# Three-slot staging of the early output rows in hop 0 of the GNN kernel: the vector engine's wait on the row loads

A Trainium2 kernel in raw Bass, reviewed for correctness before it was run.

## The reference

~~~python
import numpy as np
import jax
import jax.numpy as jnp
def _softmax(x, axis=-1):
    return jax.nn.softmax(x, axis=axis)
def _gelu(x):
    return jax.nn.gelu(x, approximate=True)
def _silu(x):
    return jax.nn.silu(x)
def _sigmoid(x):
    return jax.nn.sigmoid(x)
def _layernorm(x, axis=-1, eps=1e-05):
    m = jnp.mean(x, axis=axis, keepdims=True)
    v = jnp.var(x, axis=axis, keepdims=True)
    return (x - m) / jnp.sqrt(v + eps)
def _scatter_add(tgt, idx, src, axis=0):
    return tgt.at[idx].add(src)
def _segment_sum(src, seg, n):
    return jax.ops.segment_sum(src, seg, n)
kernel_name = 'mk_gnn_preln_d1_gnn_r32_e59da9'
def setup_inputs(seed: int=0):
    np.random.seed(seed)
    _w = jnp.asarray
    def _rec_inputs():
        import jax
        import jax.numpy as jnp
        _gk = jax.random.key(seed)
        x = -0.0003713 + 1 * jax.random.normal(jax.random.fold_in(_gk, 1), (50000, 128), jnp.float32)
        src = jax.random.randint(jax.random.fold_in(_gk, 2), (25000,), 0, 50000, jnp.int32)
        dst = jax.random.randint(jax.random.fold_in(_gk, 3), (25000,), 0, 50000, jnp.int32)
        _o = jnp.argsort(dst, stable=True)
        src = src[_o]
        dst = dst[_o]
        edge_type_64 = jax.random.randint(jax.random.fold_in(_gk, 12), (25000,), 0, 64, jnp.int32)
        return (x, src, dst, edge_type_64)
    x, src, dst, edge_type_64 = _rec_inputs()
    def _L0_gnn_setup():
        import jax, jax.numpy as jnp
        import numpy as np
        N_HOPS = 3
        N_ENTITIES = 3125
        EMB = 128
        N_EDGES = 18750
        N_REL = 64
        key = jax.random.key(seed)
        k1, k2, k3, k4, k5, k6 = jax.random.split(key, 6)
        entity_emb = jax.random.normal(k1, (N_ENTITIES, EMB), dtype=jnp.float32)
        edge_emb = jax.random.normal(k2, (N_REL, EMB), dtype=jnp.float32)
        q_w = jax.random.normal(k3, (EMB, EMB), dtype=jnp.float32) * (1.0 / np.sqrt(EMB))
        k_w = jax.random.normal(k4, (EMB, EMB), dtype=jnp.float32) * (1.0 / np.sqrt(EMB))
        edge_index = jax.random.randint(k5, (2, N_EDGES), 0, N_ENTITIES, dtype=jnp.int64)
        edge_type = jax.random.randint(k6, (N_EDGES,), 0, N_REL, dtype=jnp.int64)
        return {'entity_emb': entity_emb, 'edge_emb': edge_emb, 'q_w': q_w, 'k_w': k_w, 'edge_index': edge_index, 'edge_type': edge_type, 'mess_dropout': 0}
    _L0_gnn_all = _L0_gnn_setup()
    _L0_gnn_in = {k: v for k, v in _L0_gnn_all.items() if k in ('edge_emb', 'q_w', 'k_w')}
    del _L0_gnn_all
    return {'x': x, 'src': src, 'dst': dst, 'edge_type_64': edge_type_64, 'L0_gnn_edge_emb': _L0_gnn_in['edge_emb'], 'L0_gnn_q_w': _L0_gnn_in['q_w'], 'L0_gnn_k_w': _L0_gnn_in['k_w']}
def reference(x, src, dst, edge_type_64, L0_gnn_edge_emb, L0_gnn_q_w, L0_gnn_k_w):
    import jax
    import jax.numpy as jnp
    def _L0_gnn_ref(entity_emb, edge_emb, q_w, k_w, edge_index, edge_type, mess_dropout):
        import jax, jax.numpy as jnp
        import numpy as np
        N_HOPS = 3
        N_ENTITIES = 3125
        EMB = 128
        N_EDGES = 18750
        N_REL = 64
        head = edge_index[0]
        tail = edge_index[1]
        rel = edge_emb[edge_type]
        n = entity_emb.shape[0]
        agg = entity_emb
        out = jnp.zeros_like(entity_emb)
        for _ in range(N_HOPS):
            h = agg[head]
            t = agg[tail]
            left = h @ q_w
            right = jnp.tanh(rel * t @ k_w)
            att = jnp.sum(left * right, axis=1)
            seg_max = jax.ops.segment_max(att, head, num_segments=n)
            e = jnp.exp(att - seg_max[head])
            seg_sum = jax.ops.segment_sum(e, head, num_segments=n)
            w = e / seg_sum[head]
            msg = w[:, None] * rel * t
            summed = jax.ops.segment_sum(msg, head, num_segments=n)
            cnt = jax.ops.segment_sum(jnp.ones_like(att), head, num_segments=n)
            agg = summed / jnp.maximum(cnt, 1.0)[:, None]
            norm = jnp.linalg.norm(agg, axis=1, keepdims=True)
            agg = agg / jnp.maximum(norm, 1e-12)
            out = out + agg + entity_emb
        return out
    edge_index = jnp.stack([src, dst])
    h = jnp.maximum(_layernorm(x, axis=-1), 0.0)
    x = x + _L0_gnn_ref(h, L0_gnn_edge_emb, L0_gnn_q_w, L0_gnn_k_w, edge_index, edge_type_64, 0)
    return x
_drawn_inputs = setup_inputs
def setup_inputs(seed=0):
    import zlib
    import numpy as np
    out = dict(_drawn_inputs(seed))
    spreads = {}
    factors = {}
    for name, (base, spread) in spreads.items():
        noise = np.random.default_rng([zlib.crc32(name.encode()), seed]).standard_normal(out[name].shape)
        drawn = base * np.exp(spread * noise) if base else spread * noise
        out[name] = jnp.asarray(drawn.astype(out[name].dtype))
    for name, factor in factors.items():
        out[name] = (out[name] * factor).astype(out[name].dtype)
    return out
~~~

## The kernel before

This version deadlocked:

~~~text
DeadlockException: Deadlock detected!
simulate(): machine quiescent with 17 timeline(s) still parked — deadlock:
  core 0 I-102: parked on SemWait { wait: SyncWait { sync_type: semaphore, id: 133, ant_name: Some("s_oh"), wait_mode: sem_ge_imm, wait_value: Some(5), wait_reg: None }, receive_overhead_ns: 0 }
  core 0 I-14744: parked on SemWait { wait: SyncWait { sync_type: semaphore, id: 156, ant_name: Some("s_rtT"), wait_mode: sem_ge_imm, wait_value: Some(3), wait_reg: None }, receive_overhead_ns: 4 }
  core 0 I-1521: parked on SemWait { wait: SyncWait { sync_type: semaphore, id: 155, ant_name: Some("s_rt"), wait_mode: sem_ge_imm, wait_value: Some(3), wait_reg: None }, receive_overhead_ns: 8 }
  core 0 I-17900: parked on SemWait { wait: SyncWait { sync_type: semaphore, id: 155, ant_name: Some("s_rt"), wait_mode: sem_ge_imm, wait_value: Some(3), wait_reg: None }, receive_overhead_ns: 12 }
  core 0 I-7928: parked on SemWait { wait: SyncWait { sync_type: semaphore, id: 183, ant_name: Some("s_xe2"), wait_mode: sem_ge_imm, wait_value: Some(32), wait_reg: None }, receive_overhead_ns: 7 }
  core 0 I-7929: parked on DeviceAcquire { device: Engine { engine: DVE, component: WAIT_STAGE }, role: OTHER, parts: DeviceParts { mask: 65535, mode: 0 } }
  core 0 I-7930: parked on DeviceAcquire { device: Engine { engine: DVE, component: WAIT_STAGE }, role: OTHER, parts: DeviceParts { mask: 65535, mode: 0 } }
[cut]
~~~

Parts that the change does not touch are left out, as marked.

~~~python
from contextlib import ExitStack
import concourse.bass as bass
from concourse import mybir
F32 = mybir.dt.float32
I32 = mybir.dt.int32
U8 = mybir.dt.uint8
BF16 = mybir.dt.bfloat16
ALU = mybir.AluOpType
ACT = mybir.ActivationFunctionType
N, E, D, NREL = 50000, 25000, 128, 64
HOPS = 3
R = 125
NT = E // R
P = 128
NS = NT * P
Q = NT // 2
GT = 4
NG = NT // GT
NP = NG // 2
TS = 5
RS = 4
GH = NG // 2
NB = 5
LAG = NB + 1
DE = 16
NDE = 13
XE = 3
EROWS = P * DE
SC = 256
LOGN = 15
DC = 8
DROWS = P * DC
ZC = 1000
NZ = N * D // (P * ZC)
ND = -(-(N - NDE * EROWS) // DROWS)
BIG = 2.0e38
LOWEST = -1.0e38
EPS = 1e-5
PADKEY = 65536.0
NOSEG = 200.0
NTYPES_PAD = 64.0
LN_SUM, LN_DIF, LN_Q, LN_A, LN_Y, LN_RS, LN_NB = range(7)
LN_D2, LN_V, LN_VE = LN_A, LN_DIF, LN_Q
RSQRT_BITS = 1597463007.0
NPH = LOGN - 8
UNITS = [[g for g in (h + 2 * k, h + 2 * k + 1) if g < h + GH] for h in (0, GH) for k in range((GH + 1) // 2)]
NU = len(UNITS)
STEPS = [NU + 2, NG + 3, NG + 3]
SOFT_AT = [NU // 2 + 1, GH + 2, GH + 2]
PARTS = [34, 10, 10]
CARRY_AT = [SOFT_AT[h] + (h > 0) + -(-Q // PARTS[h]) + 1 for h in range(HOPS)]
# ... lines 52 to 72 left out
def gnn_kernel(nc, x, src, dst, etype, edge_emb, q_w, k_w, out):
    ctx = ExitStack()
    with ctx:
        def sb(name, shape, dt=F32):
            return ctx.enter_context(nc.sbuf_tensor(name, shape, dt))
        def sem(name):
            return ctx.enter_context(nc.semaphore(name))
        def dram(name, shape, dt=F32):
            return nc.dram_tensor(name, shape, dt, kind="Internal").ap()
# ... lines 82 to 124 left out
        G_, WGF, WGB, GN, GNEG, WGFN, WGBN, GNNEG = range(8)
# ... lines 126 to 150 left out
        C_M, C_Z, C_D, C_F, C_ZS, C_G = range(6)
# ... lines 152 to 173 left out
        LH, LT, LS, LL, LF, LB, LSP = range(7)
# ... lines 175 to 177 left out
        whrow = erow[:, 4, :]
        xe = [rt[:, Q + w * DE:Q + (w + 1) * DE, :] for w in range(XE)]
        he = rt[:, Q + XE * DE:Q + (XE + 1) * DE, :]
        zeros = thT[:, :, :].rearrange("p n f -> p (n f)")[:, 0:ZC]
        xd = [hr[:, w * DC:(w + 1) * DC, :] for w in range(2)]
# ... lines 183 to 186 left out
        ps = [ctx.enter_context(nc.psum_tensor(f"ps{i}", [P, GT, D], F32)) for i in range(8)]
        def bank(k):
            return ps[k][:, :, :].rearrange("p n f -> p (n f)")
        B_TR, B_KW, B_Z, B_REL, B_T, B_S = 0, 1, 2, 4, 5, 7
        S_LIN, S_ROW, S_CAR, S_W, S_FIX, S_COL = 0, 128, 328, 332, 200, 456
# ... lines 192 to 249 left out
        s_do = sem("s_do")
        s_xe = [sem(f"s_xe{u}") for u in range(XE)]
        s_oe = [sem(f"s_oe{u}") for u in range(XE)]
        s_he = sem("s_he")
        s_de = sem("s_de")
# ... lines 255 to 286 left out
        def _(sp):
# ... lines 288 to 314 left out
            def load_early(c):
                if c < NDE:
                    if c >= XE:
                        sp.wait_ge(s_oe[c % XE], 16 * (c // XE))
                    sp.dma_start(xe[c % XE], early_rows(x, c)).then_inc(s_xe[c % XE], 16)
            def store_early(c):
                sp.wait_ge(s_de, c + 1)
                sp.dma_start(early_rows(out, c), xe[c % XE]).then_inc(s_oe[c % XE], 16)
            load_early(0)
            sp.dma_start(segbc[:, :, :].rearrange("p n f -> p (n f)"),
# ... lines 325 to 426 left out
            for u in range(2):
                sp.wait_ge(s_od[u], 16 * len(range(u, ND, 2)))
            for u in range(XE):
                sp.wait_ge(s_oe[u], 16 * len(range(u, NDE, XE)))
        @block.gpsimd
        def _(pool):
            G = nc.gpsimd
# ... lines 434 to 459 left out
            for h in range(HOPS):
# ... lines 461 to 472 left out
                if h == HOPS - 1:
                    for u in range(2):
                        pool_wait(s_od[u], 16 * len(range(u, ND, 2)))
                    for u in range(XE):
                        pool_wait(s_oe[u], 16 * len(range(u, NDE, XE)))
                for g in range(NG):
                    pool_wait(s_ag, c0 + g + 1)
# ... lines 480 to 485 left out
        def _(dve):
            V = nc.vector
# ... lines 488 to 657 left out
            ch(V.tensor_copy(whrow, flags[:, NT:2 * NT]))
            ch.note(V.tensor_scalar(lx[LSP][:, 0, 0:R], cur[:, 0, :], keyc[:, :], None, ALU.is_equal))
            ch.note(V.tensor_copy(erow[:, GN, 0:NT - 1], erow[:, G_, 1:NT]))
            ch(V.memset(erow[:, GN, NT - 1:NT], 0.0))
            ch.note(V.tensor_tensor(erow[:, WGF, :], erow[:, G_, :], whrow, ALU.mult))
            ch(V.tensor_tensor(erow[:, WGB, :], erow[:, GN, :], whrow, ALU.mult))
            ch.note(V.tensor_copy(rows[:, 0:4, :], erow[:, 0:4, :]))
            ch(V.tensor_scalar(rows[:, 4:8, :], erow[:, 0:4, :], BIG, -BIG, ALU.mult, ALU.add))
            to_pe()
            ch.note(V.tensor_copy(lcol[:, :], bank(1)[:, 0:NT]))
            ch.note(V.tensor_copy(lidx[:, :], bank(1)[:, NT:2 * NT]))
            ch.note(V.tensor_copy(mfl[:, :, :].rearrange("p k n -> p (k n)"), bank(2)[:, 0:2 * NT]))
            ch.note(V.tensor_copy(bcg[:, 0:2, :].rearrange("p k n -> p (k n)"), bank(5)[:, 0:2 * NT]))
            ch.note(V.tensor_copy(bcg[:, 2, :], bank(6)[:, 0:NT]))
            ch(V.tensor_copy(spm[:, :], bank(3)[:, 0:Q]))
            def whole_segments(add, b, state):
                op0, op1 = (ALU.mult, ALU.add) if add else (ALU.add, ALU.max)
                GFt, GBt = (gf[:, b, :], gb[:, b, :]) if add else (gfn[:, b, :], gbn[:, b, :])
                half = slice(b * Q, (b + 1) * Q)
                rg, rgn, rwf, rwb = (rows[:, k, half] for k in ((G_, GN, WGF, WGB) if add else (GNEG, GNNEG, WGFN, WGBN)))
                none = 0.0 if add else LOWEST
                ch.note(V.tensor_copy(seg_xf[:, :], seg_x[:, :]))
                ch.note(V.tensor_copy(seg_xb[:, :], seg_x[:, :]))
                if b == 0:
                    ch.note(V.memset(rscan[0][:, 0:1], none))
                else:
                    ch.note(V.tensor_copy(rscan[0][:, 0:1], cell[:, state:state + 1]))
                ch.note(V.memset(rcar[1][:, Q - 1:Q], none))
                ch.note(V.tensor_tensor_scan(seg_f[:, :], GFt, seg_x[:, :], none, op0, op1))
                ch(V.tensor_tensor_scan(seg_b[:, ::-1], GBt[:, ::-1], seg_x[:, ::-1], none, op0, op1))
                to_pe()
                ch.note(V.tensor_tensor_scan(rscan[0][:, 1:Q + 1], rwf, row(0), rscan[0][:, 0:1], op0, op1))
                ch(V.tensor_tensor_scan(rscan[1][:, ::-1], rwb[:, ::-1], row(1)[:, ::-1], none, op0, op1))
                ch.note(V.tensor_tensor(rcar[0][:, :], rg, rscan[0][:, 0:Q], op0))
                ch(V.tensor_tensor(rcar[1][:, 0:Q - 1], rgn[:, 0:Q - 1], rscan[1][:, 1:Q], op0))
                to_pe()
                car = bank(B_S)[0:Q, S_CAR:S_CAR + 2]
                ch.note(V.tensor_tensor(seg_xf[:, 0:1], seg_x[:, 0:1], car[:, 0:1], op1))
                ch(V.tensor_tensor(seg_xb[:, R - 1:R], seg_x[:, R - 1:R], car[:, 1:2], op1))
                ch.note(V.tensor_tensor_scan(seg_f[:, :], GFt, seg_xf[:, :], none, op0, op1))
                ch(V.tensor_tensor_scan(seg_b[:, ::-1], GBt[:, ::-1], seg_xb[:, ::-1], none, op0, op1))
                ch(V.tensor_tensor(seg_f[:, :], seg_f[:, :], seg_b[:, :], op1))
                if add:
                    ch(V.tensor_tensor(seg_f[:, :], seg_f[:, :], seg_x[:, :], ALU.subtract))
            def to_columns(dest, b):
                to_pe()
                ch(V.tensor_copy(dest[:, b * Q:(b + 1) * Q], bank(B_S)[:, S_W:S_W + Q]))
            for b in range(2):
                ch(V.memset(seg_x[:, :], 1.0))
                whole_segments(True, b, C_Z)
                ch.note(V.tensor_copy(cell[:, C_Z:C_Z + 1], rscan[0][:, Q:Q + 1]))
                ch(V.tensor_scalar(seg_f[:, :], seg_f[:, :], 1.0, None, ALU.max))
                ch(V.reciprocal(wlin[:, 0:R], seg_f[:, :]))
                to_columns(invc, b)
            ch(V.tensor_scalar(invc[:, :], invc[:, :], 1.0, None, ALU.min))
            def softmax(h, b):
                dve.wait_ge(s_att, h * NG + (b + 1) * GH)
                if h > 0 and b == 0:
                    ch(V.tensor_tensor(att2, att2, att[:, 0:Q], ALU.subtract))
                    ch(V.tensor_tensor(att2, att2, spm[:, :], ALU.mult))
                    ch(V.tensor_tensor(att[:, 0:Q], att[:, 0:Q], att2, ALU.add))
                to_pe()
                ch(V.tensor_copy(seg_x[:, :], bank(B_S)[0:Q, S_LIN:S_LIN + R]))
                whole_segments(False, b, C_M)
                if b == 0:
                    ch.note(V.tensor_copy(cell[:, C_M:C_M + 1], rscan[0][:, Q:Q + 1]))
                else:
                    ch(V.tensor_tensor(cell[:, C_D:C_D + 1], cell[:, C_M:C_M + 1], seg_f[0:1, 0:1], ALU.subtract))
                    ch(V.tensor_scalar(cell[:, C_D:C_D + 1], cell[:, C_D:C_D + 1], 0.0, None, ALU.min))
                V.tensor_tensor(seg_x[:, :], seg_x[:, :], seg_f[:, :], ALU.subtract).then_inc(s_exp, 1)
                dve.wait_ge(s_expd, 2 * h + b + 1)
                if b == 1:
                    ch(V.tensor_tensor(cell[:, C_ZS:C_ZS + 1], cell[:, C_Z:C_Z + 1], cell[:, C_F:C_F + 1], ALU.mult))
                whole_segments(True, b, C_ZS)
                if b == 0:
                    ch.note(V.tensor_copy(cell[:, C_Z:C_Z + 1], rscan[0][:, Q:Q + 1]))
                ch(V.reciprocal(seg_f[:, :], seg_f[:, :]))
                if b == 1:
                    ch.note(V.tensor_tensor(cell[:, C_G:C_G + 1], cell[:, C_ZS:C_ZS + 1], seg_f[0:1, 0:1], ALU.mult))
                ch(V.tensor_tensor(wlin[:, 0:R], seg_x[:, :], seg_f[:, :], ALU.mult))
                to_columns(wcol, b)
                half = slice(b * Q, (b + 1) * Q)
                ch.note(V.tensor_tensor(wfl[:, :, 0], wcol[:, half], mfl[:, 0, half], ALU.mult))
                V.tensor_tensor(wfl[:, :, 1], wcol[:, half], mfl[:, 1, half], ALU.mult).then_inc(s_wf, 1)
            def carries(h, b):
                half = slice(b * Q, (b + 1) * Q)
                if b == 0:
                    ch(V.memset(scF[:, 0:1], 0.0))
                else:
                    ch(V.tensor_tensor(scF[:, 0:1], s_half[:, :], col(0), ALU.mult))
                dve.wait_ge(s_part, 2 * h + b + 1)
                part = bank(B_S)[:, 0:2 * Q].rearrange("p (n k) -> p k n", k=2)
                ch.note(V.tensor_tensor_scan(scF[:, 1:Q + 1], bcg[:, 0, half], part[:, 1, :], scF[:, 0:1], ALU.mult, ALU.add))
                ch.note(V.tensor_tensor_scan(scB[:, ::-1], bcg[:, 1, half][:, ::-1], part[:, 0, ::-1], 0.0, ALU.mult, ALU.add))
                ch(V.memset(cT[:, 1, Q - 1:Q], 0.0))
                if b == 0:
                    ch.note(V.tensor_copy(s_half[:, :], scF[:, Q:Q + 1]))
                ch.note(V.tensor_tensor(cT[:, 0, :], bcg[:, 2, half], scF[:, 0:Q], ALU.mult))
                ch(V.tensor_tensor(cT[:, 1, 0:Q - 1], bcg[:, 2, b * Q + 1:(b + 1) * Q], scB[:, 1:Q], ALU.mult))
                to_pe()
                if b == 0 and h > 0:
                    dve.wait_ge(s_cy[1], 32 * h)
                if b == 1:
                    dve.wait_ge(s_cy[0], 32 * (h + 1))
                V.tensor_copy(fxr[:, :, :].rearrange("p k f -> p (k f)"), bank(B_S)[0:Q, S_FIX:S_FIX + 2 * D]).then_inc(s_fix, 1)
            def weights(h, j):
                if h == 0 and j == 0:
                    dve.wait_ge(s_bc, 16)
                if j >= 2:
                    dve.wait_ge(s_T, h * NG + j - 1)
                for t in range(GT):
                    n = j * GT + t
                    ins = V.tensor_scalar(wr[:, (j % 2) * GT + t, :], segbc[:, n, :], lcol[:, n:n + 1], wcol[:, n:n + 1],
                                          ALU.is_equal, ALU.mult)
                ins.then_inc(s_w, 1)
            def norms(h, i):
                dve.wait_ge(s_nr, h * NG + NB * (i + 1))
                v, y, a, z = (nwt[:, k, :] for k in range(4))
                ch(V.tensor_scalar(v, ssq[:, i % 2, :], 1e-30, None, ALU.max))
                ch(V.tensor_scalar(y.bitcast(I32), v.bitcast(I32), -0.5, RSQRT_BITS, ALU.mult, ALU.add))
                for k in range(3):
                    ch(V.scalar_tensor_tensor(a, y, -0.5, y, ALU.mult, ALU.mult))
                    ch(V.tensor_tensor(a, a, v, ALU.mult))
                    ch(V.scalar_tensor_tensor(z, a, 1.5, y, ALU.add, ALU.mult))
                    y, z = z, y
                ch(V.scalar_tensor_tensor(nsc[:, :], y, 1e12, invc[:, i * NB * GT:(i + 1) * NB * GT], ALU.min, ALU.mult))
            def scale(h, j):
                u = j % NB
                if h < HOPS - 1:
                    V.tensor_tensor(rt[:, tiles(j), :], rt[:, tiles(j), :],
                                    nsc[:, u * GT:(u + 1) * GT].unsqueeze(2).to_broadcast([P, GT, D]), ALU.mult).then_inc(s_ag, 1)
                    return
                dve.wait_ge(s_fl[j % 2], 48 * (j // 2 + 1))
                for t in range(GT):
                    n = j * GT + t
                    ch.note(V.scalar_tensor_tensor(rt[:, n, :], rt[:, n, :], nsc[:, u * GT + t:u * GT + t + 1], base_in[j % 2][:, t, :],
                                                   ALU.mult, ALU.add))
                ch.join()
                ch(V.tensor_tensor(rt[:, tiles(j), :], rt[:, tiles(j), :], one_in[j % 2], ALU.add))
                V.tensor_tensor(rt[:, tiles(j), :], rt[:, tiles(j), :], two_in[j % 2], ALU.add).then_inc(s_ag, 1)
            def sums(h, j):
                weights(h, j)
                if j >= LAG:
                    if (j - LAG) % NB == 0:
                        norms(h, (j - LAG) // NB)
                    scale(h, j - LAG)
                dense("sums", h, j, 1)
            def early_out(c):
                dve.wait_ge(s_he, c + 1)
                V.scalar_tensor_tensor(flat2(xe[c % XE]), flat2(he), 3.0, flat2(xe[c % XE]), ALU.mult, ALU.add).then_inc(s_de, 1)
            def types_hot(g):
                dve.wait_ge(s_ty[g % 2], 16 * (g // 2 + 1))
                if g >= 2:
                    dve.wait_ge(s_rel, g - 1)
                V.tensor_scalar(ohT[0:NREL, g % 2, :], typ[0:NREL, g % 2, :], pcol[0:NREL, :], None, ALU.is_equal).then_inc(s_oh, 1)
            def product(h, g):
                if h == 0:
                    if g == GH:
                        for u in range(XE):
                            dve.wait_ge(s_oe[u], 16 * len(range(u, NDE, XE)))
                    dve.wait_ge(s_rele, g + 1)
                else:
                    dve.wait_ge(s_t[g % TS], t_value(h, g))
                    dve.wait_ge(s_rl[g % RS], 16 * ((h - 1) * slot_total(g % RS, RS) + uses(g, RS)))
                V.tensor_tensor(rt[:, tiles(g), :], ring(tr, g, TS), ring(relr, g, RS), ALU.mult).then_inc(s_rt, 1)
            def base_rows(g):
                V.scalar_tensor_tensor(flat2(ring(xr, g, TS)), flat2(ring(hr, g, RS)), 3.0, flat2(ring(xr, g, TS)),
                                       ALU.mult, ALU.add).then_inc(s_ac, 1)
            def scores(h, g):
                left, n = (hr, RS) if h == 0 else (xr, TS)
                wide = h > 0 and g < GH
                def score(t):
                    if t == 0:
                        dve.wait_ge(s_zz, h * NG + g + 1)
                        if h * NG + g > 0:
                            dve.wait_ge(s_att, h * NG + g)
                        if h > 0:
                            dve.wait_ge(s_lc[g % TS], 16 * ((h - 1) * slot_total(g % TS, TS) + uses(g, TS)))
                    z = bank(B_Z + 2 * (g % 2) + t // 2)[:, (t % 2) * 2 * D:(t % 2) * 2 * D + D] if wide else ps[B_Z + g % 2][:, t, :]
                    if wide and t % 2 == 0:
                        V.tensor_copy(att2[:, g * GT + t:g * GT + t + 2],
                                      bank(B_Z + 2 * (g % 2) + t // 2).rearrange("p (n f) -> p n f", n=2)[:, :, D])
                    ins = V.scalar_tensor_tensor(junk[:, t, :], z, 1.0, left[:, (g % n) * GT + t, :],
                                                 ALU.mult, ALU.mult, accum_out=att[:, g * GT + t:g * GT + t + 1])
                    if t == GT - 1:
                        ins.then_inc(s_att, 1)
                return [lambda t=t: score(t) for t in range(GT)]
            for h in range(HOPS):
                for s in range(STEPS[h]):
                    if h == 0:
                        unit = UNITS[s] if s < NU else []
                        old = UNITS[s - 1] if 0 < s <= NU else []
                        older = UNITS[s - 2] if s > 1 else []
                        for i, g in enumerate(unit):
                            dve.wait_ge(s_t[g % TS], t_value(0, g))
                            for t in range(GT):
                                j = (g % TS) * GT + t
                                ch.note(V.bn_stats(stats[:, i * GT + t, :], tr[:, j, :]))
                                ch.note(V.bn_stats(stats[:, (2 + i) * GT + t, :], xr[:, j, :]))
                        if s < NDE:
                            dve.wait_ge(s_xe[s % XE], 16 * (s // 2 + 1))
                            for t in range(DE):
                                ch.note(V.bn_stats(stats[:, 4 * GT + t, :], xe[s % XE][:, t, :]))
                        ch.join()
                        between = []
                        for g in older:
                            between += scores(0, g)
                        if old:
                            between += [lambda: dve.wait_ge(s_lh, s)]
                        between += [lambda g=g: product(0, g) for g in old]
                        between += [lambda g=g: types_hot(g) for g in unit]
                        between += [lambda g=g: base_rows(g) for g in old]
                        if 0 < s <= NDE:
                            between += [lambda: early_out(s - 1)]
                        if unit:
                            layer_norm(stats, lns[s % 2], 4 * GT + (DE if s < NDE else 0), s_ln, between)
                        else:
                            for work in between:
                                work()
                    else:
                        if s < NG:
                            product(h, s)
                        dense("edges", h, s, 2, scores(h, s - 3) if s >= 3 else ())
                    if s == SOFT_AT[h]:
                        softmax(h, 0)
                    if s == CARRY_AT[h]:
                        carries(h, 0)
                    for j in sums_at(h, s):
                        sums(h, j)
                for j in sums_before(h):
                    sums(h, j)
                softmax(h, 1)
                for j in sums_left(h):
                    sums(h, j)
                carries(h, 1)
                for j in range(GH, NG):
                    sums(h, j)
                scale(h, NG - LAG)
                norms(h, NG // NB - 1)
                for j in range(NG - NB, NG):
                    scale(h, j)
                if h < HOPS - 1:
                    dve.wait_ge(s_ag, h * NG + GH + 1)
                    to_pe()
                    ch(V.tensor_copy(ucol[:, :], col(1)))
                    to_pe()
                    ch(V.tensor_copy(qwT[:, D:D + 1], col(2)))
        @block.scalar
        def _(act):
            A = nc.scalar
            act.wait_ge(s_zero, 2)
            zt = ntab_d.rearrange("n f -> (n f)").rearrange("(z p c) -> z p c", p=P, c=ZC)
            for z in range(NZ):
                act.dma_start(zt[z], zeros).then_inc(s_z, 16)
            act.wait_ge(s_qT, 1)
            A.copy(qwT[:, 0:D], ps[7][:, 0, :]).then_inc(s_qTs, 1)
            def relu_rows(ln, n0, src_, dst_, n):
                for t in range(n):
                    ins = A.activation(dst_[:, t, :], src_[:, t, :], ACT.Relu, bias=ln[:, LN_NB, n0 + t:n0 + t + 1],
                                       scale=ln[:, LN_RS, n0 + t:n0 + t + 1])
                return ins
            def turned(h, g):
                act.wait_ge(s_rtT, h * NG + g + 1)
                if h * NG + g >= 2:
                    act.wait_ge(s_rg, h * NG + g - 1)
                A.copy(rtT[:, (g % 2) * GT:(g % 2 + 1) * GT, :], ps[B_TR][:, :, :]).then_inc(s_rtTs, 1)
            def tanh(h, g):
                act.wait_ge(s_rg, h * NG + g + 1)
                if h * NG + g >= 2:
                    act.wait_ge(s_zz, h * NG + g - 1)
                A.activation(thT[:, (g % 2) * GT:(g % 2 + 1) * GT, :], ps[B_KW][:, :, :], ACT.Tanh).then_inc(s_th, 1)
            def related(g):
                act.wait_ge(s_rel, g + 1)
                if g >= RS:
                    act.wait_ge(s_rs[g % RS], 16 * (g // RS))
                    act.wait_ge(s_rt, g - RS + 1)
                A.copy(ring(relr, g, RS), ps[B_REL][:, :, :]).then_inc(s_rele, 1)
            def dense(c):
                act.wait_ge(s_dln, c + 1)
                if c > 0:
                    act.wait_ge(s_do, c)
                relu_rows(dlns, 0, xd[c % 2], hd, DC).then_inc(s_dh, 1)
            def dense_in(what, h, s):
                if (what, h, s) in dense_at:
                    dense(dense_at[what, h, s])
            def exps(h, b):
                act.wait_ge(s_exp, 2 * h + b + 1)
                if b == 1:
                    A.activation(cell[:, C_F:C_F + 1], cell[:, C_D:C_D + 1], ACT.Exp)
                A.activation(seg_x[:, :], seg_x[:, :], ACT.Exp).then_inc(s_expd, 1)
            def sums(h, j):
                n0 = h * NG + j
                act.wait_ge(s_T, n0 + 1)
                if j >= 2 * NB and j % NB == 0:
                    act.wait_ge(s_ag, n0 - 2 * NB + 1)
                if n0 > 0:
                    act.wait_ge(s_sq, GT * n0)
                for t in range(GT):
                    n = j * GT + t
                    k = (j % NB) * GT + t
                    A.activation(sqj[:, t, :], ps[B_T + j % 2][:, t, :], ACT.Square, scale=invc[:, n:n + 1],
                                 accum_out=ssq[:, j // NB % 2, k:k + 1]).then_inc(s_sq, 1)
                A.copy(rt[:, tiles(j), :], ps[B_T + j % 2][:, :, :]).then_inc(s_nr, 1)
                dense_in("sums", h, j)
            act.wait_ge(s_z, 16 * NZ)
            for h in range(HOPS):
                for s in range(STEPS[h]):
                    if h == 0:
                        unit = UNITS[s] if s < NU else []
                        old = UNITS[s - 1] if 0 < s <= NU else []
                        for g in old:
                            turned(0, g)
                        for i in range(2):
                            if i < len(old):
                                tanh(0, old[i])
                            if i < len(unit):
                                related(unit[i])
                        if unit:
                            act.wait_ge(s_ln, s + 1)
                            if s >= 2:
                                act.wait_ge(s_att, UNITS[s - 2][-1] + 1)
                            for i, g in enumerate(unit):
                                relu_rows(lns[s % 2], i * GT, ring(tr, g, TS), ring(tr, g, TS), GT)
                                ins = relu_rows(lns[s % 2], (2 + i) * GT, ring(xr, g, TS), ring(hr, g, RS), GT)
                            ins.then_inc(s_lh, 1)
                        if s < NDE:
                            if s > 0:
                                act.wait_ge(s_de, s)
                            relu_rows(lns[s % 2], 4 * GT, xe[s % XE], he, DE).then_inc(s_he, 1)
                    else:
                        if s < NG:
                            turned(h, s)
                        if 1 <= s <= NG:
                            tanh(h, s - 1)
                        dense_in("edges", h, s)
                    if s == SOFT_AT[h]:
                        exps(h, 0)
                    for j in sums_at(h, s - 1):
                        sums(h, j)
                for j in (*sums_at(h, STEPS[h] - 1), *sums_before(h)):
                    sums(h, j)
                exps(h, 1)
                for j in (*sums_left(h), *range(GH, NG)):
                    sums(h, j)
        @block.tensor
        def _(pe):
            T = nc.tensor
            pe.wait_ge(s_const, 3)
            pe.wait_ge(s_cl, 48)
            T.transpose(ps[7][:, 0, :], qw[:, :], ident[:, :]).then_inc(s_qT, 1)
            for i in range(NPH):
                for way, (kk, vv) in enumerate(((kbuf[0], vbuf), (kT[0], vT))):
                    pe.wait_ge(s_srt, 2 * i + way + 1)
                    for c in range(2):
                        T.transpose(ps[0][:, c, :], kk[:, c * P:(c + 1) * P], ident[:, :])
                        ins = T.transpose(ps[1][:, c, :], vv[:, c * P:(c + 1) * P], ident[:, :])
                    ins.then_inc(s_xp, 1)
            segs = [0]
            def asked():
                segs[0] += 1
                pe.wait_ge(s_seg, segs[0])
            def to_tiles(lin_, out_):
                for b in range(2):
                    ins = T.transpose(out_[:, b * Q:(b + 1) * Q], lin_[:, b, :], ident[0:Q, 0:Q])
                return ins
            pe.wait_ge(s_qTs, 1)
            asked()
            to_tiles(lx[LT], bank(0)[:, NT:2 * NT])
            to_tiles(lx[LH], bank(0)[:, 0:NT]).then_inc(s_segp, 1)
            asked()
            T.matmul(col(0, Q), onesr[:, 0:Q], hp[0:1, 1, 1:2], start=True, stop=True)
            for k in range(2):
                for b in range(2):
                    ins = T.transpose(bank(4)[0:1, k * NT + b * Q:k * NT + (b + 1) * Q], gcol[:, k, b:b + 1], ident[0:Q, 0:Q])
            ins.then_inc(s_segp, 1)
            to_tiles(lx[LS], bank(1)[:, 0:NT])
            to_tiles(lx[LL], bank(1)[:, NT:2 * NT])
            to_tiles(lx[LF], bank(2)[:, 0:NT])
            to_tiles(lx[LB], bank(2)[:, NT:2 * NT])
            asked()
            T.transpose(bank(3)[:, 0:Q], lx[LSP][:, 0, :], ident[0:Q, 0:Q])
            T.matmul(bank(5)[:, 0:2 * NT], onesr[:, :], erow[:, WGF:WGB + 1, :].rearrange("p k n -> p (k n)"), start=True, stop=True)
            T.matmul(bank(6)[:, 0:NT], onesr[:, :], erow[:, G_, :], start=True, stop=True).then_inc(s_segp, 1)
            def whole_segments():
                asked()
                T.transpose(row(0), seg_f[:, R - 1:R], ident[0:Q, 0:Q])
                T.transpose(row(1), seg_b[:, 0:1], ident[0:Q, 0:Q]).then_inc(s_segp, 1)
                asked()
                for k in range(2):
                    ins = T.transpose(bank(B_S)[0:Q, S_CAR + k:S_CAR + k + 1], rcar[k][:, :], ident[0:1, 0:1])
                ins.then_inc(s_segp, 1)
            def to_columns():
                asked()
                T.transpose(bank(B_S)[:, S_W:S_W + Q], wlin[:, :], ident[0:Q, 0:Q]).then_inc(s_segp, 1)
            for b in range(2):
                whole_segments()
                to_columns()
            def turn(h, g):
                pe.wait_ge(s_rt, h * NG + g + 1)
                if h * NG + g > 0:
                    pe.wait_ge(s_rtTs, h * NG + g)
# ... lines 1059 to 1158 left out
_INS = ['x', 'src', 'dst', 'edge_type_64', 'L0_gnn_edge_emb', 'L0_gnn_q_w', 'L0_gnn_k_w']
def kernel(**inputs):
# ... lines 1161 to 1166 left out
    for name in _INS:
        a = _np.ascontiguousarray(inputs[name])
        arrays[f"in_{name}_dram"] = a
        args.append(nc.dram_tensor(f"in_{name}_dram", a.shape, _mybir.dt.from_np(a.dtype), kind="ExternalInput").ap())
    args.append(nc.dram_tensor("out_0_dram", (50000, 128), _mybir.dt.float32, kind="ExternalOutput").ap())
# ... lines 1172 to 1175 left out
~~~

## The change

While hop 0 runs, the kernel also streams 13 chunks of node rows through SBUF. For each chunk it computes the layer norm, applies ReLU, adds three times the result to `x` and stores the rows to `out`. The chunks rotate through `XE = 3` staging slots in the second half of `rt`, which the edge products need only from group `GH` on. The change makes the vector engine's load wait count trips per slot in the same unit, `XE`, as the loads and stores already do.

~~~diff
--- before.py
+++ after.py
@@ -854,9 +854,9 @@
                                 j = (g % TS) * GT + t
                                 ch.note(V.bn_stats(stats[:, i * GT + t, :], tr[:, j, :]))
                                 ch.note(V.bn_stats(stats[:, (2 + i) * GT + t, :], xr[:, j, :]))
                         if s < NDE:
-                            dve.wait_ge(s_xe[s % XE], 16 * (s // 2 + 1))
+                            dve.wait_ge(s_xe[s % XE], 16 * (s // XE + 1))
                             for t in range(DE):
                                 ch.note(V.bn_stats(stats[:, 4 * GT + t, :], xe[s % XE][:, t, :]))
                         ch.join()
                         between = []
~~~

## The check

The check is the build for the chip, then a run in the instruction-level simulator with its race detector on. The run must end, and the outputs must be finite and agree with the reference within bounds. The ways it can end:

A. it passes
B. a data race: two accesses to the same memory (SBUF, PSUM or DRAM) that nothing orders, a PSUM bank conflict among them
C. a semaphore race: a wait that different increments can meet, or an increment or clear that is not ordered with a wait and can change what the wait sees
D. deadlock or hang: instructions wait on each other for ever, whether the build finds the cycle, the simulator stops, or the run times out
E. NaN or inf turns up in an output or on the way
F. wrong values: finite, but they differ from the reference by more than the check allows
G. a read of memory that was never written or still holds another tile's data, or an access out of bounds
H. the build refuses the kernel: no space, an operand or instruction that the hardware rules do not allow, or a check of the builder such as low-precision accumulation
I. the chip stops the program with an error

## The review, before the run

**The changed wait.** Chunk `s` lives in `xe[s % XE]`. It is load number `s // 3 + 1` on that slot, and each load adds 16 to `s_xe[s % XE]`.
- The new target `16 * (s // XE + 1)` gives 16, 16, 16 for s = 0..2, then 32 for 3..5, 48 for 6..8, 64 for 9..11 and 80 for 12.
- The loads per slot over 13 chunks are 5, 4 and 4, so every target is reached exactly.
- The old formula asked for 32 on slot 2 at s = 2. That needs load 5, which waits for store 2, which waits for this same DVE step. This is the reported park on `s_xe2`.
- The other parks follow from it. `s_oh >= 5` needs `types_hot(4)`, and `s_rt >= 3` needs `product(0, 2)`; both are later work of DVE step 2. `s_rtT >= 3` then lacks that product.

**Slot reuse.** `load_early(c)` waits `s_oe[c % XE] >= 16 * (c // XE)`, so the store of chunk c-3 has landed.
- That store waits `s_de >= c-2`, which `early_out(c-3)` raises.
- `early_out` waits `s_he`, so ACT has finished reading the slot, and the `bn_stats` reads precede `s_ln`.
- The chain closes, and each slot has only one load or store in flight. No DMA semaphore can therefore be met by increments of two transfers.

**`he`, single buffer.** ACT writes chunk s after `act.wait_ge(s_de, s)`, which means `early_out(s-1)` has read it. DVE reads it after `s_he >= c+1`. DVE step s runs `early_out(s-1)` inside step s, and ACT needs that step's `s_ln`. There is no cycle: chunk 12 is normalised at step 12 and written out at step 13 (`0 < s <= NDE`).

**`lns[s % 2]`.** DVE rewrites it at step s+2. `early_out(s)` at step s+1 has already waited for ACT's `s_he`, so it is safe. Columns `4 * GT + DE = 32` match the `stats` index used.

**Hand-over of `rt`.** The slots and `he` cover tiles 100..163 of `rt`; `tiles(g)` runs over NT = 200.
- `UNITS` gives 13 units per half, so group 25 is first multiplied at s = 14, after `early_out(12)` at s = 13.
- `product` waits for 80, 64 and 64 on the three `s_oe`, from `len(range(u, NDE, XE))`, which are the exact totals.
- SP's final waits and the pool waits in the last hop use the same counts.
- Sums of the first half touch only tiles below 100.

**Other uses of the slot count.** `load_early`, `store_early`, `early_out`, ACT's `relu_rows` and the closing waits all use `XE`. The changed line was the only visible early-row count left in units of 2. The `// 2` and `% 2` on `typ`, `xd` and `base_in` belong to two-slot rings.

**Numerics, shapes, PSUM.** Values, operands, dtypes and banks are untouched. The simulator had already accepted the build up to step 2.

**Least trust: SP's program order, which is not shown.**
- `load_early(2)` must come before SP's wait `s_oh >= 5`, because DVE raises that only after it has passed the chunk-2 load wait.
- `store_early(12)` must come before SP waits for `types_hot` of unit 14. In step 14 those follow `product(0, 25)`, which itself waits for every early store, so a type load for unit 15 placed ahead of that store would hang.
- A schedule that worked with two slots stays valid with three, because the load wait only gets weaker. A schedule re-timed along with `XE` could close such a cycle.
- Aliases of `rt` in the hidden declarations are a smaller risk, since `he` lies at tiles 148..163.

Chances: A 70%, B 6%, C 2%, D 15%, E 1%, F 3%, G 1%, H 1%, I 1%.

Forecast: A.

## The result

The version failed with a data race.

~~~text
PsumBankConflict: PSUM bank conflict (core 0): PE WRITE(ps7) and the earlier DVE READ(ps7) both use PSUM bank 7, partitions 0-31, and nothing orders them: the earlier instruction is DVE instruction #2681 and engine PE is only synchronized with DVE instructions through #2670. Two engines may not access one 2048-byte PSUM bank within the same 32-partition quadrant at the same time, reads included and whether or not their bytes overlap (here partitions 0-127 on DVE and 0-127 on PE): the bank is one single-ported RAM per partition and the hardware does not arbitrate. On trn2 the NEFF runs to completion and NRT reports TRAINIUM_NC_ERROR_TYPE_PSUM_COLLISION (NRT_EXEC_COMPLETED_WITH_ERR, code 1004), a colliding read can return corrupted data and a colliding Activation or DVE write is mostly dropped; measured for every pairing of a PE write, an Activation read or write and a DVE read or write in one block, clean across quadrants and across banks. Order the two with a semaphore wait, or put them on different banks. (neuron-cc's scheduler fences such pairs, in a pass concourse does not run; Tile serializes the accesses to each PSUM bank.)
Prior Instruction I-10317 : DVE TensorTensor out=[dt.float32@scF_set:[[101, 128], [1, 1]]] in=[dt.float32@s_half_set:[[1, 128], [1, 1]], dt.float32@ps7_set+456:[[512, 128], [1, 1]]] op=AluOpType.mult  update:S[s_dve]++1
Current Instruction I-19169 :  PE Matmult wait:S[s_wf]>=2 out=[dt.float32@ps7_set+456:[[512, 128], [1, 1]]] in=[dt.float32@cell_set+5:[[8, 1], [1, 1]], dt.float32@onesr_set:[[128, 1], [1, 128]]] start_tensor_calc=True stop_tensor_calc=True tile_size=(32, 128) tile_position=(0, 0) 
~~~

## The repair

A later version passed the same check. Against the failing version:

~~~diff
--- before.py
+++ after.py
@@ -735,23 +735,23 @@
                 if b == 1:
                     ch.note(V.tensor_tensor(cell[:, C_G:C_G + 1], cell[:, C_ZS:C_ZS + 1], seg_f[0:1, 0:1], ALU.mult))
                 ch(V.tensor_tensor(wlin[:, 0:R], seg_x[:, :], seg_f[:, :], ALU.mult))
                 to_columns(wcol, b)
                 half = slice(b * Q, (b + 1) * Q)
                 ch.note(V.tensor_tensor(wfl[:, :, 0], wcol[:, half], mfl[:, 0, half], ALU.mult))
                 V.tensor_tensor(wfl[:, :, 1], wcol[:, half], mfl[:, 1, half], ALU.mult).then_inc(s_wf, 1)
             def carries(h, b):
                 half = slice(b * Q, (b + 1) * Q)
+                dve.wait_ge(s_part, 2 * h + b + 1)
                 if b == 0:
                     ch(V.memset(scF[:, 0:1], 0.0))
                 else:
                     ch(V.tensor_tensor(scF[:, 0:1], s_half[:, :], col(0), ALU.mult))
-                dve.wait_ge(s_part, 2 * h + b + 1)
                 part = bank(B_S)[:, 0:2 * Q].rearrange("p (n k) -> p k n", k=2)
                 ch.note(V.tensor_tensor_scan(scF[:, 1:Q + 1], bcg[:, 0, half], part[:, 1, :], scF[:, 0:1], ALU.mult, ALU.add))
                 ch.note(V.tensor_tensor_scan(scB[:, ::-1], bcg[:, 1, half][:, ::-1], part[:, 0, ::-1], 0.0, ALU.mult, ALU.add))
                 ch(V.memset(cT[:, 1, Q - 1:Q], 0.0))
                 if b == 0:
                     ch.note(V.tensor_copy(s_half[:, :], scF[:, Q:Q + 1]))
                 ch.note(V.tensor_tensor(cT[:, 0, :], bcg[:, 2, half], scF[:, 0:Q], ALU.mult))
                 ch(V.tensor_tensor(cT[:, 1, 0:Q - 1], bcg[:, 2, b * Q + 1:(b + 1) * Q], scB[:, 1:Q], ALU.mult))
                 to_pe()
~~~

## Which parts matter

Each of these was run through the same check:

- only the part of the repair at lines 744 to 744 (from `if b == 0:`) of the failing version: passed the check
- only the part of the repair at lines 748 to 748 (from `dve.wait_ge(s_part, 2 * h + b + 1)`) of the failing version: failed with a data race, as before

## Why

**The fault.** It lies in `carries`, which the change did not touch. With `b == 1` its first instruction is `ch(V.tensor_tensor(scF[:, 0:1], s_half[:, :], col(0), ALU.mult))`. The line `dve.wait_ge(s_part, 2 * h + b + 1)` comes only after it. `col(0)` is a PSUM column: the message shows it as `ps7_set+456`, which agrees with `B_S` = 7 and `S_COL` = 456. So the vector engine reads the column before it waits for `s_part`.

**Order of events.**
- In `softmax(h, 1)` DVE writes `cell[:, C_G:C_G + 1]`, the factor that carries the first half's sum into the second half's scale.
- It then calls `to_columns(wcol, b)`, whose PE counterpart holds only one transpose into `S_W`. Last, it raises `s_wf`.
- PE waits `S[s_wf]>=2`, then multiplies `cell_set+5` (`C_G` = 5) with `onesr` into `ps7_set+456`. `s_wf` rises once per `softmax` call, so the value 2 belongs to the second call, `softmax(0, 1)`.
- DVE meanwhile goes on through `sums_left(0)` to `carries(0, 1)`, the first place with an instruction of the printed form, and reads the column.
- According to the tool, PE is ordered only with DVE instructions up to #2670. The read is #2681, and the PE write came later.

The message names the bank, but the dataflow is wrong as well. The read is meant to take the product that this PE matmul delivers, and it ran before that matmul. `scF[:, 0:1]` was therefore seeded from whatever the column held earlier. The shown earlier writer is the setup matmul `T.matmul(col(0, Q), ...)`; others may stand in the omitted lines.

**Why it appeared now.** The previous version parked in hop 0, at step 2 of the DVE loop. With `16 * (s // XE + 1)` the run completes all steps of hop 0 and gets to `carries(0, 1)`, which the deadlocked run had not reached. The changed line does not cause the race. It lets the run reach it.

**The repair.** It puts the `s_part` wait at the head of `carries` and deletes it from its old place.
- The insertion alone (line 744) passed the check. It is the cure: the read now waits for a PE signal that belongs to the same half, so both the bank access and the value are ordered.
- The deletion alone (line 748) failed as before. It has no part in the cure. With the wait at the head, the second wait for the same value holds nothing back.
- For `b == 0` the first instruction is a memset of `scF`, which does not touch PSUM. The moved wait matters for `b == 1`.

This is more than silencing the checker. The check also compares outputs, and it passed with the inserted line alone.

**What stays open.** The PE code that writes the column and raises `s_part` is among the omitted lines. That the increment follows the column write is inferred from the passing run and from the matmul carrying the `s_wf` wait. Which DVE instruction #2670 is was not counted out. The values the racing version would have produced were not run to the end.

## On a chip

Yes, it can do harm. By the Trainium skill's PSUM page, a VectorE read and a TensorE write in the same bank and quadrant at the same time raise `PSUM_COLLISION`, and the read can return wrong data. By the code, even without an overlap in time a read that runs ahead of the matmul seeds `scF` with an old column value, so the second half's carries can be wrong.

## The review in hindsight

The arithmetic on the changed wait was right: the run passed every step of hop 0, and no deadlock came from the SP order that the review trusted least.

The step that went wrong is "Numerics, shapes, PSUM. Values, operands, dtypes and banks are untouched. The simulator had already accepted the build up to step 2." It assumed that untouched code is proven code. A run that parked at step 2 proves nothing about `softmax`, `carries` and the later hops, which that run did not reach and the change lets run. The data race got 6%.

The visible code was enough to raise the suspicion. `T.matmul(col(0, Q), ...)` shows that `col(0)` is a PE output. The other reads of `bank(B_S)`, `row` and `col` in the shown segment, softmax and carry code come after a `to_pe()` or a semaphore wait. The `col(0)` read in `carries` comes before that function's first wait.

`C_G` is written in `softmax(h, 1)`, and the PE side of `to_columns` writes only `S_W`. So the value has to cross to PE and back later, and the wait that `carries` makes for the same half, on `s_part`, is the likely one to cover it; it stands below the read.

## What to carry to other kernels

When a change removes a deadlock, the code after the old stopping point was not reached by the deadlocked run; review it as new code, however old its text is. For each PSUM operand, find the PE instruction that delivers that value and the wait that puts the read after it. A wait below the first read of a group protects only the reads that follow it. The Trainium skill's PSUM page asks for semaphore guards by bank and quadrant, so a single-column read needs the same care as a whole bank.
